# A change to a kernel

A Trainium2 kernel in raw Bass. Each change is traced through the code before it is run; then its result is given, and at the end why.

## The inputs

From the reference program:

~~~python
kernel_name = 'mk_conv_attn_hybrid_d2_conv_nhwc256_r2_eed214'
~~~

The reference program's inputs, by name, type and shape:

~~~text
x: float32 [4, 48, 48, 128]
L0_conv_sin: float32 [48, 48, 16]
L0_conv_cos: float32 [48, 48, 16]
L0_conv_mask: float32 [8, 2304, 2304]
L0_conv_Wq: float32 [128, 128]
L0_conv_bq: float32 [128]
L0_conv_Wk: float32 [128, 128]
L0_conv_bk: float32 [128]
L0_conv_Wv: float32 [128, 128]
L0_conv_bv: float32 [128]
L0_conv_dw_w: float32 [5, 5, 1, 128]
L0_conv_dw_b: float32 [128]
L0_conv_Wo: float32 [128, 128]
L0_conv_bo: float32 [128]
L1_attn_Wq: float32 [128, 128]
L1_attn_bq: float32 [128]
L1_attn_Wk: float32 [128, 128]
L1_attn_bk: float32 [128]
L1_attn_Wv: float32 [128, 128]
L1_attn_bv: float32 [128]
L1_ffn_Wr: float32 [128, 8]
L1_ffn_br: float32 [8]
L1_ffn_W1: float32 [8, 128, 256]
L1_ffn_b1: float32 [8, 256]
L1_ffn_W2: float32 [8, 256, 128]
L1_ffn_b2: float32 [8, 128]
L1_ffn_gamma: float32 [128]
L1_ffn_beta: float32 [128]
~~~

## The kernel

This version passes the check below. Parts that the changes do not touch are left out, as marked.

~~~python
from contextlib import ExitStack
import numpy as np
import concourse.bass as bass
from concourse import mybir
F32 = mybir.dt.float32
BF16 = mybir.dt.bfloat16
ALU = mybir.AluOpType
ACT = mybir.ActivationFunctionType
AX = mybir.AxisListType
P = 128
B, H, W, C = 4, 48, 48, 128
N = H * W
HEADS = 8
D = C // HEADS
TILES = N // P
HT = TILES // 2
GB = 3
GW = GB * P
NG = TILES // GB
CH = 2 * GW
NCH = N // CH
BANK = 512
GROUP = 4
PAD = 2
# ... lines 25 to 31 left out
Q_SLOTS = [0, 0, 0, 1, 1, 2]
# ... lines 33 to 36 left out
FH = FF // P
TOPK = 2
CAPACITY = float(-(-B * N * 1.25 // E))
LOWEST = -3.0e38
def sem_maker(nc, ctx, prefix):
    return lambda name: ctx.enter_context(nc.semaphore(f"{prefix}_{name}"))
def buffers(nc, ctx, prefix):
    def sb(name, shape, dt=F32):
        return ctx.enter_context(nc.sbuf_tensor(f"{prefix}_{name}", shape, dt))
    def ps(name, shape):
        return ctx.enter_context(nc.psum_tensor(f"{prefix}_{name}", shape, F32))
    return sb, ps
def alone(engine):
    engine.nop(nofuse=True)
def cols(b, g):
    return slice(g * b, (g + 1) * b)
# ... lines 53 to 57 left out
def load_first_head(sp, s, K, Q, V_next, b, loaded):
# ... lines 59 to 64 left out
    for part in range(3):
        first, count = Q_SLOTS.index(part), Q_SLOTS.count(part)
# ... lines 67 to 69 left out
def layer0_front(nc, a, s, ident, taps, conv_bias, mask, K, Q, V_first, tail, vpad_home, stored, p3_last):
    with ExitStack() as ctx:
        sb, ps = buffers(nc, ctx, "f")
        sem = sem_maker(nc, ctx, "f")
# ... lines 74 to 78 left out
        V = tail[:, 0:HEADS * TILES * D].rearrange("p (h t d) -> p h t d", h=HEADS, t=TILES)
# ... lines 80 to 82 left out
        weights = sb("weights", [P, 5, C])
        rows = sb("rows", [1, 6, C])
        biases = sb("biases", [P, 6])
# ... lines 86 to 100 left out
        weights_in, mask_in = sem("weights_in"), sem("mask_in")
        angles_in = [sem(f"angles{c}_in") for c in range(NCH)]
        x_first, x_in = sem("x_first"), [sem(f"x{b}_in") for b in range(B)]
        constants, prep, scaled_k, rotated_w = sem("constants"), sem("prep"), sem("scaled_k"), sem("rotated_w")
        small_ready, small_taken = sem("small_ready"), sem("small_taken")
# ... lines 106 to 219 left out
        def _(act):
# ... lines 221 to 223 left out
            def take_v(b, g):
                if g == 0 and b:
                    act.wait_ge(v_stored[b - 1], 16)
                act.wait_ge(vps_ready, use_of(b, g, False) + 1)
                dst = V[:, :, cols(GB, g), :].rearrange("p h t d -> p t h d")
                src = vps_bank(b, place_of(b, g, False))[:, 0:GW].rearrange("p (t h d) -> p t h d", t=GB, h=HEADS)
                act.activation(dst, src, ACT.Copy).then_inc(vps_taken, 1)
            def take_v_image(b, g):
# ... lines 232 to 236 left out
                dst = image[:, PAD + g * rows_of:PAD + (g + 1) * rows_of, PAD:PAD + W]
                src = vps_bank(b, place_of(b, g, True))[:, 0:GW].rearrange("p (h w) -> p h w", w=W)
# ... lines 239 to 335 left out
        def _(dve):
# ... lines 337 to 345 left out
            def aggregate(b):
# ... lines 347 to 350 left out
                dve.scalar_tensor_tensor(out=moments[:, 1:2], in0=mv[:, 0:1], scalar=mv[:, 0:1], in1=mv[:, 1:2],
                                         op0=ALU.mult, op1=ALU.add).then_inc(stats_ready, 1)
            def variance(b):
# ... lines 354 to 356 left out
                dve.tensor_tensor(var[:, :], group[:, 0:1], group[:, 0:1], ALU.mult).then_inc(norm_step, 1)
# ... lines 358 to 361 left out
            def normalise(b):
# ... lines 363 to 365 left out
                dve.tensor_scalar(XT[:, b % X_SLOTS, :], XT[:, b % X_SLOTS, :], group[:, 0:1], rstd[:, :], ALU.subtract, ALU.mult).then_inc(xn_ready, 1)
            def with_cos(u):
# ... lines 368 to 371 left out
                dve.scalar_tensor_tensor(out=wide(t1[:, u % 2, :], 0), in0=bank_pair(2 * u), scalar=biases[:, 2 * m:2 * m + 1],
                                         in1=wide(cosT, c), op0=ALU.add, op1=ALU.mult).then_inc(t1_ready, 1)
            def with_sin(u):
                b, m, c = at(u)
                dve.wait_ge(mm_ready, 2 * u + 2)
                dve.scalar_tensor_tensor(out=bank_pair(2 * u + 1), in0=bank_pair(2 * u + 1), scalar=biases[:, 2 * m + 1:2 * m + 2],
                                         in1=wide(sinT, c), op0=ALU.add, op1=ALU.mult).then_inc(t2_ready, 1)
            def add(u):
# ... lines 380 to 384 left out
                dve.tensor_tensor(wide(rot_sum[:, m, :], c), bank_pair(2 * u + 1), wide(t1[:, u % 2, :], 0), ALU.add).then_inc(sum_ready, 1)
            statistics(0, range(NG))
            aggregate(0)
            dve.wait_ge(weights_in, 16 * 8)
            dve.tensor_scalar(weights[:, 2, :], weights[:, 2, :], D ** -0.5, None, ALU.mult).then_inc(scaled_k, 1)
            dve.tensor_scalar(rows[:, 2, :], rows[:, 2, :], D ** -0.5, None, ALU.mult).then_inc(scaled_k, 1)
            variance(0)
            dve.wait_ge(scaled_k, 2)
            for of in (weights, rows):
                for src_i in (0, 2):
                    src = of[:, src_i, :].rearrange("p (i two) -> p i two", two=2)
                    dst = of[:, src_i + 1, :].rearrange("p (i two) -> p i two", two=2)
# ... lines 397 to 401 left out
            dve.tensor_copy(biases[:, :], small[:, 0:6]).then_inc(small_taken, 1)
            dve.tensor_copy(taps[:, 0:TAPS], small[:, 8:8 + TAPS]).then_inc(small_taken, 1)
            dve.wait_ge(small_taken, 2)
            dve.tensor_tensor(conv_bias[:, :], biases[:, 4:5], biases[:, 5:6], ALU.add).then_inc(small_taken, 1)
# ... lines 406 to 426 left out
def layer0_core(nc, s, ident, taps, mask, K, Q, V_next, PT, tail, vpad, stored, p3_last, first_num, first_in, first_den, den_in):
    with ExitStack() as ctx:
        sb, ps = buffers(nc, ctx, "c")
        sem = sem_maker(nc, ctx, "c")
        S = sb("S", [P, 4, N])
        part_max = sb("part_max", [P, 4, NCH])
        row_max = sb("row_max", [P, 4])
        V = sb("V", [P, B * TILES, 2 * D])
        O = sb("O", [P, 2, B, 2 * P])
        conv = sb("conv", [P, 2, N // 2])
        Sps = ps("Sps", [P, 2, 2, BANK])
        Tps = ps("Tps", [P, 3, BANK])
        Ops = ps("Ops", [P, 2, 2 * P])
# ... lines 440 to 442 left out
        s_ready, s_taken = sem("s_ready"), sem("s_taken")
        max_ready, shifted = sem("max_ready"), sem("shifted")
        t_ready, exp_done, pt_used = sem("t_ready"), sem("exp_done"), sem("pt_used")
        o_taken, o_stored = sem("o_taken"), sem("o_stored")
# ... lines 447 to 465 left out
        S_SLOTS, T_SLOTS, O_SLOTS = 2, 3, 1
        ROW_SLOTS = 4
# ... lines 468 to 470 left out
        def _(sp):
# ... lines 472 to 477 left out
            def load_half(h):
                sp.dma_start(vpad[:, bass.ds((h % 2) * HALF_IN, HALF_IN)],
                             s["vpad_load"][h // 2][:, bass.ds((h % 2) * HALF_OUT, HALF_IN)]).then_inc(vpad_in, 16)
            def store_half(h):
                sp.wait_ge(conv_step, CONV_STEPS * (h + 1))
                alone(sp)
                sp.dma_start(s["conv_store"][h // 2][h % 2], conv[:, bass.ds(h % 2, 1), :].rearrange("p a n -> p (a n)")).then_inc(conv_stored, 16)
            def columns(ip):
                return bass.ds((ip % HEAD_PAIRS) * (2 * P), 2 * P)
            def load_q(ip):
                source = s["q_load"][ip // HEAD_PAIRS][ip % HEAD_PAIRS]
                for part in range(3):
                    first, count = Q_SLOTS.index(part), Q_SLOTS.count(part)
# ... lines 491 to 496 left out
            def store_pair(ip):
                o = O[:, bass.ds(ip % 2, 1), :, :].rearrange("p a b q -> p (a b) q")
                sp.wait_ge(o_stored, 16 * STORES * (ip + 2))
                sp.wait_ge(o_taken, 2 * (ip + 1) + O_SLOTS)
# ... lines 501 to 504 left out
            def step(ip):
# ... lines 506 to 509 left out
                sp.wait_ge(s_taken, ROWS * NCH * (ip + 1) + S_SLOTS)
# ... lines 511 to 546 left out
            def load_first(half, channels):
                sp.dma_start(first_num[channels, half, :, :],
                             s["o_load"][0][channels, :, cols(N // 2, half)]).then_inc(first_in[half], 16)
            sp.wait_ge(s_taken, ROWS * NCH * (PAIRS - 1) + S_SLOTS)
            load_first(0, slice(0, C))
            store_half(HEADS - 1)
            sp.wait_ge(s_taken, ROWS * NCH * PAIRS + S_SLOTS)
# ... lines 554 to 560 left out
        def _(pool):
# ... lines 562 to 565 left out
            with pool.Fori(0, HEADS // 2) as hh:
                for hp in range(2):
# ... lines 568 to 570 left out
                    with pool.Fori(0, ROUNDS) as i:
                        for slot in range(ROW_SLOTS):
                            pool.wait_ge(max_ready, ROW_SLOTS * ((2 * hh + hp) * ROUNDS + i) + slot + 1)
                            alone(pool)
                            pool.tensor_scalar(S[:, slot, :], S[:, slot, :], -1.0, row_max[:, slot:slot + 1],
                                               ALU.mult, ALU.add).then_inc(shifted, 1)
        @block.scalar
        def _(act):
            act.sem_inc(exp_done, T_SLOTS)
            act.sem_inc(o_stored, 2 * 16 * STORES)
            def place_v(h, half, first=False):
# ... lines 582 to 587 left out
                act.activation(V[:, images, 0:D], V_next[:, images, :], ACT.Copy).then_inc(v_placed, 1)
            def exp(ip, b):
                for g, group in enumerate(T_GROUPS):
# ... lines 591 to 595 left out
                    if group is SPLIT:
                        dst = PT[:, b % 2, TILES - 2:TILES, :].rearrange("p k (t q) -> p t k q", t=2)
                        src = Tps[:, g % T_SLOTS, :].rearrange("p (t k q) -> p t k q", t=2, k=2)
                    else:
                        t, first = group[0]
                        dst = PT[:, b % 2, first:first + 4, cols(P, t)]
                        src = Tps[:, g % T_SLOTS, :].rearrange("p (k q) -> p k q", q=P)
                    act.activation(dst, src, ACT.Exp, scale=-1.0).then_inc(exp_done, 1)
            def take_o(ip, p, half):
# ... lines 605 to 608 left out
                act.activation(O[:, bass.ds(p, 1), cols(2, half), :].rearrange("p a b q -> p (a b) q"), Ops[:, :, :],
                               ACT.Copy).then_inc(o_taken, 1)
# ... lines 611 to 641 left out
        def _(dve):
            dve.sem_inc(s_taken, S_SLOTS)
            def conv_tap(ip, k):
# ... lines 645 to 651 left out
                dst = conv[:, bass.ds(h % 2, 1), :].rearrange("p a (h w) -> p (a h) w", w=W)
                dve.scalar_tensor_tensor(out=dst, in0=window[:, :, 0:W], scalar=taps[:, bass.ds(tap, 1)],
                                         in1=dst, op0=ALU.mult, op1=ALU.add).then_inc(conv_step, 1)
            def chunk(ip, p, r, c):
# ... lines 656 to 658 left out
                dve.tensor_tensor_reduce(
# ... lines 660 to 662 left out
                    scale=1.0, scalar=LOWEST, op0=ALU.add, op1=ALU.max,
                    accum_out=part_max[:, r % ROW_SLOTS, c:c + 1]).then_inc(s_taken, 1)
            def row_maximum(ip, r):
                slot = r % ROW_SLOTS
                dve.wait_ge(s_taken, ROWS * NCH * ip + NCH * (r + 1) + S_SLOTS)
                dve.tensor_reduce(row_max[:, slot:slot + 1], part_max[:, slot, :], AX.X, ALU.max).then_inc(max_ready, 1)
# ... lines 669 to 689 left out
        def _(pe):
            pe.sem_inc(t_ready, TG * ROW_SLOTS // 2)
            pe.sem_inc(pt_used, V_GROUPS)
            pe.sem_inc(o_taken, O_SLOTS)
            def scores(ip, p, r, c, first=False):
# ... lines 695 to 700 left out
                pe.wait_ge(s_taken, ROWS * NCH * ip + n + 1)
# ... lines 702 to 715 left out
            def values(ip, half, group):
                if group == 0:
                    pe.wait_ge(o_taken, 2 * ip + half + 1)
                    pe.wait_ge(v_placed, 2 * (ip // HEAD_PAIRS) + half + 1)
                pe.wait_ge(exp_done, TG * (B * ip + 2 * half + (2 if group else 1)) + T_SLOTS)
                for i in V_TILES[group]:
                    j = i % COLS
                    kt, image = i % TILES, i // TILES
                    b = 2 * half + image
                    last = pe.matmul(Ops[32 * j:32 * (j + 1), image, :], V[:, b * TILES + kt, :], PT[:, image, kt, :],
                                     start=kt < COLS, stop=kt >= TILES - COLS)
                last.then_inc(pt_used, 1)
            def pair(ip, p, start=False, end=False):
                for b in range(B):
                    def ahead(i):
                        r, c = 2 * b + LEAD + i // NCH, i % NCH
                        if r < ROWS:
                            scores(ip, p, r, c, first=start)
# ... lines 734 to 765 left out
            for r in range(LEAD):
                for c in range(NCH):
                    scores(0, 0, r, c, first=True)
# ... lines 769 to 776 left out
                values(PAIRS - 1, 1, group)
def layer1_attention(nc, a, s, ident, conv_bias, x1, ln2, ln2T, sums, first_num, first_in, first_den, den_in):
    with ExitStack() as ctx:
        sb, ps = buffers(nc, ctx, "l")
        sem = sem_maker(nc, ctx, "l")
        SEG = N // D
# ... lines 783 to 789 stand in the diff
        inv8 = ln2T[0:HEADS, 3, :]
        PT = ln2T[:, 3, :].rearrange("p (t q) -> p t q", t=TILES)
# ... lines 792 to 806 stand in the diff
        stats = sb("stats", [P, TILES, 6])
        mv = sb("mv", [P, TILES, 2])
        sd = sb("sd", [P, TILES])
        root = sb("root", [P, 1])
        rstd = sb("rstd", [P, TILES])
        part_max = sb("part_max", [P, 2, NG])
# ... lines 813 to 820 left out
        Sps = ps("Sps", [P, 3, BANK])
        Tps = ps("Tps", [P, 3, BANK])
        Ops = ps("Ops", [P, 2, BANK])
        weights_in, constants, small_ready, small_taken = sem("weights_in"), sem("constants"), sem("small_ready"), sem("small_taken")
        half_in, conv_in, x_in = sem("half_in"), sem("conv_in"), sem("x_in")
        inv_stored, inv_in = sem("inv_stored"), sem("inv_in")
# ... lines 827 to 832 stand in the diff
        q_staged, s_ready, s_taken = sem("q_staged"), sem("s_ready"), sem("s_taken")
        max_ready, p_ready, inv_step, row_step = sem("max_ready"), sem("p_ready"), sem("inv_step"), sem("row_step")
        moments_ready, rstd_step, rstd_ready, ln2_ready = sem("moments_ready"), sem("rstd_step"), sem("rstd_ready"), sem("ln2_ready")
# ... lines 836 to 848 stand in the diff
            return O_PREP + (O_PREP + TILES) * b + qt + NG * prep
        block = ctx.enter_context(nc.Block())
        @block.sync
        def _(sp):
            def load_half(i, half):
                sp.dma_start(num[:, :, :], s["o_load"][i][:, :, half * HN:(half + 1) * HN]).then_inc(half_in, 16)
# ... lines 855 to 865 left out
            for i in range(1, B):
# ... lines 867 to 873 left out
                sp.wait_ge(var_ready, i)
                load_x(i)
                store_inverses(i)
                sp.dma_start(z[:, :], s["inv_load"][i].unsqueeze(1).to_broadcast([HEADS, D, N])).then_inc(inv_in, 16)
                sp.wait_ge(half_taken, 2 * i - 1)
                load_half(i, 1)
# ... lines 880 to 885 stand in the diff
                last = pool.tensor_scalar(spread[:, cols(D, h)], ones[:, 0:D], ident[0:HEADS, h:h + 1], None, ALU.mult)
            last.then_inc(constants, 1)
            pool.wait_ge(small_taken, 3)
            pool.memset(power[:, :], -0.5)
            def bias(b):
                pool.wait_ge(x_in, 32 * (b + 1))
                for g in range(NG):
                    last = pool.tensor_tensor(xin[:, cols(GB, g), :], xin[:, cols(GB, g), :], bo_all[:, :, :], ALU.add)
                last.then_inc(x_biased, 1)
            def deviation(n):
                pool.wait_ge(moments_ready, GB * (n + 1))
                pool.tensor_scalar(rstd2[:, cols(GB, n)], moments[:, cols(GB, n), 1:2].rearrange("p t a -> p (t a)"), 1e-5, None,
                                   ALU.add).then_inc(rstd_step, 1)
                pool.wait_ge(rstd_step, n + 1)
                pool.tensor_tensor(rstd2[:, cols(GB, n)], rstd2[:, cols(GB, n)], power[:, :], ALU.pow).then_inc(rstd_ready, 1)
            def normal(n):
                pool.wait_ge(rstd_ready, n + 1)
                for t in tiles_of(n):
                    last = pool.tensor_scalar(ln2[:, t, :], x1[:, t, :], moments[:, t, 0:1], rstd2[:, t:t + 1], ALU.subtract, ALU.mult)
                last.then_inc(ln2_ready, 1)
            bias(0)
            for b in range(B):
                if b + 1 < B:
                    bias(b + 1)
                else:
                    pool.wait_ge(max_ready, TILES * b + 1)
                    for n in range(NG * b):
                        normal(n)
                for n in range(NG * b, NG * (b + 1)):
                    deviation(n)
                    if b == B - 1:
# ... lines 917 to 939 stand in the diff
                    act.activation(ln2T[:, b, cols(GW, g)], Tps[:, g % T_SLOTS, 0:GW], ACT.Copy,
                                   accum_out=sums[:, b, g:g + 1]).then_inc(t_taken, 1)
            BEFORE, BEHIND = range(T_SLOTS), range(T_SLOTS, NG)
            def tile(b, qt, t, last=False, before=None, prepare=()):
                if before is not None:
                    before()
                act.wait_ge(max_ready, TILES * b + qt + 1)
                act.activation(S[:, t, :], S[:, t, :], ACT.Exp, bias=neg_max[:, t:t + 1],
                               accum_out=total[:, t:t + 1]).then_inc(p_ready, 1)
                for step in prepare:
                    step()
                for g in range(NG):
                    if g == 0:
                        act.wait_ge(o_ready, o_at(b, qt, last))
                    act.wait_ge(t_ready, t_at(b, qt, last) + g + 1)
                    act.activation(PT[:, cols(GB, g), :], Tps[:, g % T_SLOTS, 0:GW].rearrange("p (t q) -> p t q", t=GB),
                                   ACT.Copy).then_inc(t_taken, 1)
# ... lines 957 to 976 stand in the diff
            for qt in range(TILES):
                if qt in TO_EXPERTS:
                    tile(B - 1, qt, qt % 2, last=True, before=normal_part(qt, BEFORE), prepare=[normal_part(qt, BEHIND)])
                else:
                    tile(B - 1, qt, qt % 2, last=True)
        @block.tensor
        def _(pe):
            pe.wait_ge(weights_in, 16 * 8)
            pe.wait_ge(constants, 1)
            for i in range(2):
# ... lines 987 to 992 stand in the diff
                if g >= S_SLOTS:
# ... lines 994 to 999 stand in the diff
                for g in range(NG):
                    if first and g % (NG // 2) == 0:
                        pe.wait_ge(first_z, g // (NG // 2) + 1)
                    pe.wait_ge(o_taken, n + g + 1)
                    for k in range(GB):
                        tokens = first_num[:, g // (NG // 2), 0, cols(P, (g % (NG // 2)) * GB + k)] if first else z[:, cols(P, g * GB + k)]
                        last = pe.matmul(Ops[:, g % 2, cols(P, k)], tokens, weights[:, 0, :], start=True, stop=True)
                    last.then_inc(o_ready, 1)
            def transpose_ln(i, n):
                for g in range(NG):
                    pe.wait_ge(ln_ready, NG * i + g + 1)
                    pe.wait_ge(t_taken, n + g + 1)
                    for k in range(GB):
                        last = pe.transpose(Tps[:, g % T_SLOTS, cols(P, k)], ln[:, g * GB + k, :], ident[:, :])
                    last.then_inc(t_ready, 1)
            def transpose_normal(b, n):
                for g in range(NG):
                    pe.wait_ge(ln2_ready, NG * b + g + 1)
                    pe.wait_ge(t_taken, n + g + 1)
# ... lines 1019 to 1043 stand in the diff
                n = t_at(b, qt, last)
                def values(g):
                    if g == 0:
# ... lines 1047 to 1053 stand in the diff
                pe.wait_ge(p_ready, TILES * b + qt + 1)
                for g in range(NG):
                    pe.wait_ge(t_taken, n + g + 1)
                    for k in range(GB):
                        block_t = pe.transpose(Tps[:, g % T_SLOTS, cols(P, k)], S[:, t, cols(P, g * GB + k)], ident[:, :])
                    block_t.then_inc(t_ready, 1)
                    if g == 2 and last_scores is not None:
                        scores(*last_scores, groups=HELD)
                    if g > 1:
                        values(g - 2)
                values(NG - 2)
                values(NG - 1)
            def projected(t_after, o_after):
                pe.wait_ge(t_taken, t_after + T_SLOTS)
# ... lines 1068 to 1086 stand in the diff
                        prepare[qt]()
# ... lines 1088 to 1094 stand in the diff
            for qt in range(TILES):
                if qt in TO_EXPERTS:
                    transpose_normal(TO_EXPERTS.index(qt), t_at(B - 1, qt, last=True, after=False))
                following = (B - 1, qt + 1, (qt + 1) % 2) if qt + 1 < TILES else None
                if following is not None:
                    scores(*following, groups=FIRST)
                attend(B - 1, qt, qt % 2, last=True, last_scores=following)
        @block.vector
        def _(dve):
            def image(i, lo, hi):
                return x1[:, bass.ds(i * TILES + lo, hi - lo), :]
            def row(i, t):
                return x1[:, bass.ds(i * TILES + t, 1), :].rearrange("p t c -> p (t c)")
            def invert(i):
                dve.wait_ge(den_in, 16 * (i + 1))
                for x in (0, 2):
                    last = dve.tensor_tensor(den[:, x, :], den[:, x, :], den[:, x + 1, :], ALU.add)
                last.then_inc(den_step, 1)
                dve.wait_ge(den_step, 2 * i + 1)
                dve.tensor_tensor(den_sum[:, :], den[:, 0, :], den[:, 2, :], ALU.add).then_inc(den_step, 1)
                dve.wait_ge(den_step, 2 * i + 2)
                dve.reciprocal(den_sum[:, :], den_sum[:, :]).then_inc(inv_ready, 1)
            def sum_half(i, half):
                dve.wait_ge(half_in, 16 * (2 * i + half - 1))
                for x in (0, 2):
                    last = dve.tensor_tensor(num[:, x, :], num[:, x, :], num[:, x + 1, :], ALU.add)
                last.then_inc(sum_step, 1)
                dve.wait_ge(sum_step, 4 * i + 2 * half - 3)
                dve.tensor_tensor(num[:, 0, :], num[:, 0, :], num[:, 2, :], ALU.add).then_inc(sum_step, 1)
            def finish_half(i, half):
# ... lines 1125 to 1128 left out
                dve.tensor_tensor(z[:, part], num[:, 0, :], z[:, part], ALU.mult).then_inc(half_taken, 1)
# ... lines 1130 to 1132 left out
                last = dve.scalar_tensor_tensor(out=z[:, part], in0=z[:, part], scalar=conv_bias[:, :], in1=conv[:, part],
                                                op0=ALU.add, op1=ALU.add)
                if half == 1:
                    last.then_inc(z_ready, 1)
            def sum_first_pairs(half):
                dve.wait_ge(first_in[half], 16 * (half + 1))
                for x in (0, 2):
                    last = dve.tensor_tensor(first_num[:, half, x, :], first_num[:, half, x, :], first_num[:, half, x + 1, :], ALU.add)
                last.then_inc(first_sum, 1)
            def sum_first(half):
                dve.wait_ge(first_sum, half + 1)
                dve.tensor_tensor(first_num[:, half, 0, :], first_num[:, half, 0, :], first_num[:, half, 2, :], ALU.add).then_inc(first_sum, 1)
            def finish_first(half):
                dve.wait_ge(first_sum, half + 3)
                for k in range(NG // 2):
                    g = half * (NG // 2) + k
                    part = first_num[:, half, 0, cols(GW, k)]
                    dve.wait_ge(wide_ready, g + 1)
                    dve.tensor_tensor(part, Sps[:, g % S_SLOTS, 0:GW], part, ALU.mult).then_inc(wide_taken, 1)
# ... lines 1152 to 1155 left out
                dve.scalar_tensor_tensor(out=part, in0=part, scalar=conv_bias[:, :], in1=conv[:, cols(HN, half)],
                                         op0=ALU.add, op1=ALU.add).then_inc(first_z, 1)
            def group_statistics(g):
                dve.wait_ge(o_taken, g + 1 + O_SLOTS)
# ... lines 1160 to 1168 left out
            def take_projected(i, n, first=False):
                dve.wait_ge(x_biased, i + 1)
                for g in range(NG):
                    dve.wait_ge(o_ready, n + g + 1)
                    alone(dve)
                    dve.tensor_tensor(image(i, g * GB, (g + 1) * GB), Ops[:, g % 2, 0:GW].rearrange("p (t c) -> p t c", t=GB),
                                      xin[:, cols(GB, g), :], ALU.add).then_inc(o_taken, 1)
                    if first and g > 1:
                        group_variances(g - 2)
                    if first and g:
                        group_statistics(g - 1)
            def statistics(i, n):
                dve.wait_ge(o_taken, n + NG + O_SLOTS)
# ... lines 1182 to 1191 left out
            def normalise(i, first=False):
                dve.wait_ge(sd_ready, i + 1)
                dve.reciprocal(rstd[:, :], sd[:, :]).then_inc(ln_step, 2 if first else 1)
                dve.wait_ge(ln_step, 2 * i + 2)
                alone(dve)
                for g in range(NG):
                    for t in tiles_of(g):
                        last = dve.tensor_scalar(ln[:, t, :], row(i, t), mv[:, t, 0:1], rstd[:, t:t + 1], ALU.subtract, ALU.mult)
                    last.then_inc(ln_ready, 1)
            def take_v(i, n):
# ... lines 1202 to 1208 stand in the diff
            def take_scores(b, qt, t, free):
                for g in range(NG):
                    if g == 0 and free is not None:
# ... lines 1212 to 1218 stand in the diff
                dve.wait_ge(p_ready, TILES * b + qt + 1)
                dve.reciprocal(inv_total[:, t:t + 1], total[:, t:t + 1]).then_inc(inv_step, 1)
            def take_row(b, qt, t, last=False):
                dve.wait_ge(inv_step, TILES * b + qt + 1)
                dve.wait_ge(o_ready, o_at(b, qt, last) + 1)
                alone(dve)
                dve.scalar_tensor_tensor(out=row(b, qt), in0=Ops[:, t, 0:C], scalar=inv_total[:, t:t + 1], in1=row(b, qt),
                                         op0=ALU.mult, op1=ALU.add).then_inc(o_taken, 1)
            def row_statistics(b, qt, last=False):
                dve.wait_ge(o_taken, o_at(b, qt, last) + 1 + O_SLOTS)
# ... lines 1229 to 1235 left out
                dve.tensor_copy(moments[:, bass.ds(b * TILES + qt, 1), :].rearrange("p t c -> p (t c)"), row_moments[:, :]).then_inc(moments_ready, 1)
# ... lines 1237 to 1239 left out
            dve.sem_inc(o_taken, O_SLOTS)
            dve.sem_inc(s_taken, S_SLOTS)
            sum_first_pairs(0)
            invert(0)
            sum_first_pairs(1)
            sum_first(0)
            sum_first(1)
            dve.wait_ge(small_ready, 1)
# ... lines 1248 to 1254 stand in the diff
            take_projected(0, 0, first=True)
            group_variances(NG - 2)
# ... lines 1257 to 1267 stand in the diff
                    TO_V: lambda: take_v(b + 1, o_at(b, TO_V, after=False)),
                }
                behind = {
                    0: lambda: invert(b + 1),
                    1: lambda: sum_half(b + 1, 0),
                    3: lambda: finish_half(b + 1, 0),
                    5: lambda: sum_half(b + 1, 1),
                    6: lambda: finish_half(b + 1, 1),
                    8: lambda: statistics(b + 1, o_at(b, PROJECT, after=False)),
# ... lines 1277 to 1279 left out
                for qt in range(TILES):
                    t = qt % 2
                    if qt in before:
                        take_row(b, qt - 1, 1 - t)
                        before[qt]()
                        row_statistics(b, qt - 1)
                    if qt + 1 < TILES:
                        take_scores(b, qt + 1, 1 - t, t_at(b, qt))
                    else:
                        take_scores(b + 1, 0, 0, t_at(b, qt))
                    if qt + 2 < TILES:
# ... lines 1291 to 1297 stand in the diff
                    if qt in behind:
                        behind[qt]()
                    if qt and qt not in before:
                        take_values(b, qt - 1, 1 - t)
                take_values(b, TILES - 1, 1)
            def last_tile(qt, t, ahead=2, values=True):
                if ahead:
                    take_scores(B - 1, qt + 1, 1 - t, t_at(B - 1, qt, True))
# ... lines 1306 to 1317 left out
def layer1_ffn(nc, a, s, ident, x1, ln, lnT, sums, out):
    with ExitStack() as ctx:
        sb, ps = buffers(nc, ctx, "e")
        sem = sem_maker(nc, ctx, "e")
# ... lines 1322 to 1350 left out
        hid = sb("hid", [P, 2, HK, GW])
# ... lines 1352 to 1354 left out
        T_SLOTS, Y_SLOTS = 4, 2
        Hps = ps("Hps", [P, HK, BANK])
        Yps = ps("Yps", [P, T_SLOTS, BANK])
        weights_in, small_in, constants, small_ready, small_taken = sem("weights_in"), sem("small_in"), sem("constants"), sem("small_ready"), sem("small_taken")
# ... lines 1359 to 1367 left out
        def _(sp):
# ... lines 1369 to 1373 left out
            sp.dma_start(W1[:, :, :], a["W1"].rearrange("e p f -> p e f")).then_inc(weights_in, 16)
            sp.dma_start(W2[:, :, :].rearrange("p e (h d) -> p e h d", h=FH), a["W2"].rearrange("e (h p) d -> p e h d", p=P)).then_inc(weights_in, 16)
            sp.dma_start(b2[:, :, :], a["b2"].unsqueeze(0).to_broadcast([P, E, C])).then_inc(weights_in, 16)
# ... lines 1377 to 1382 left out
        def _(pool):
# ... lines 1384 to 1393 left out
            for n in range(GROUPS):
                pool.wait_ge(y_moments, n + 1)
                pool.tensor_scalar(yrstd[:, n % 2, :], ymv[:, n % 2, :, 1:2].rearrange("p t a -> p (t a)"), 1e-5, None, ALU.add).then_inc(rstd_step, 1)
# ... lines 1397 to 1399 left out
        def _(act):
            for g in range(0, NG, 2):
                act.wait_ge(t_ready, g + 1)
                act.activation(lnT[:, B - 1, cols(GW, g)], Yps[:, g % T_SLOTS, 0:GW], ACT.Copy,
                               accum_out=sums[:, B - 1, g:g + 1]).then_inc(t_taken_act, 1)
            act.wait_ge(route_dve, 2)
            act.activation(r[:, 1, :], r[:, 0, :], ACT.Exp, bias=rc[:, 0:1], accum_out=rc[:, 1:2]).then_inc(route_act, 1)
            act.wait_ge(route_dve, 9)
            act.activation(r[:, 6, :], r[:, 5, :], ACT.Exp, bias=rc[:, 3:4], accum_out=rc[:, 4:5]).then_inc(route_act, 1)
# ... lines 1409 to 1411 left out
            act.wait_ge(small_taken, 3)
            for n in range(GROUPS):
# ... lines 1414 to 1418 left out
                for i in range(HK):
                    act.wait_ge(h_ready, HK * n + i + 1)
                    act.activation(hid[:, n % 2, i, :], Hps[:, i, 0:GW], ACT.Gelu,
                                   bias=b1[:, bass.ds(expert[i // FH], 1), i % FH:i % FH + 1].rearrange("p e n -> p (e n)")).then_inc(h_taken, 1)
        @block.tensor
        def _(pe):
            for g in range(NG):
                if g >= T_SLOTS:
                    pe.wait_ge(t_taken_dve if g % 2 else t_taken_act, (g - T_SLOTS) // 2 + 1)
# ... lines 1428 to 1434 left out
            pe.transpose(Hps[:, 2, 0:E * FH], b1_rows[:, :], ident[0:E * FH, 0:E * FH]).then_inc(small_ready, 1)
# ... lines 1436 to 1444 left out
            pe.wait_ge(small_taken, 3)
            def hidden(n):
# ... lines 1447 to 1449 left out
                for i in range(HK):
                    if n:
                        pe.wait_ge(h_taken, HK * (n - 1) + i + 1)
                    pe.matmul(Hps[:, i, 0:GW], w1s[:, b % 2, i // FH, cols(P, i % FH)],
                              lnT[:, b, cols(GW, g)], start=True, stop=True).then_inc(h_ready, 1)
# ... lines 1455 to 1472 left out
        def _(dve):
            for g in range(1, NG, 2):
                dve.wait_ge(t_ready, g + 1)
                dve.tensor_scalar(lnT[:, B - 1, cols(GW, g)], Yps[:, g % T_SLOTS, 0:GW], 1.0, None, ALU.mult, ALU.add,
                                  accum_out=sums[:, B - 1, g:g + 1]).then_inc(t_taken_dve, 1)
            dve.wait_ge(small_ready, 1)
            dve.tensor_copy(gamma[:, :], Hps[:, 0, 0:C]).then_inc(small_taken, 1)
            dve.tensor_copy(beta[:, 0, :], Hps[:, 1, 0:C]).then_inc(small_taken, 1)
            dve.tensor_copy(b1[:, :, :].rearrange("p e h -> p (e h)"), Hps[:, 2, 0:E * FH]).then_inc(small_taken, 1)
# ... lines 1482 to 1532 left out
            dve.wait_ge(weights_in, 16 * 3)
            def select(b):
# ... lines 1535 to 1542 left out
                dve.tensor_scalar(b2s[:, b % 2, 0, :], b2[:, bass.ds(expert[0], 1), :].rearrange("p e n -> p (e n)"),
                                  sel[:, b, TOPK:TOPK + 1], None, ALU.mult).then_inc(half_bias, 1)
                dve.wait_ge(half_bias, 2 * b + 1)
                dve.scalar_tensor_tensor(out=b2s[:, b % 2, 0, :], in0=b2[:, bass.ds(expert[1], 1), :].rearrange("p e n -> p (e n)"),
                                         scalar=sel[:, b, TOPK + 1:TOPK + 2], in1=b2s[:, b % 2, 0, :],
                                         op0=ALU.mult, op1=ALU.add).then_inc(half_bias, 1)
            def base(b):
                dve.wait_ge(half_bias, 2 * (b + 1))
                image = ln[:, cols(TILES, b), :]
                dve.tensor_tensor(image, image, b2s[:, b % 2, :, :].to_broadcast([P, TILES, C]), ALU.add).then_inc(base_ready, 1)
            def residual(b):
                image = x1[:, cols(TILES, b), :]
                dve.tensor_tensor(image, image, beta[:, :, :].to_broadcast([P, TILES, C]), ALU.add).then_inc(res_ready, 1)
            def close(n):
# ... lines 1557 to 1560 left out
                dve.tensor_tensor(tok, Yps[:, n % Y_SLOTS, 0:GW].rearrange("p (t c) -> p t c", t=GB), tok, ALU.add).then_inc(y_taken, 1)
# ... lines 1562 to 1609 left out
def hybrid(nc, a, out):
# ... lines 1611 to 1646 left out
    with ExitStack() as ctx:
        ident = ctx.enter_context(nc.sbuf_tensor("ident", [P, P], F32))
        taps = ctx.enter_context(nc.sbuf_tensor("taps", [P, TAP_SLOTS], F32))
        conv_bias = ctx.enter_context(nc.sbuf_tensor("conv_bias", [P, 1], F32))
        ln2 = ctx.enter_context(nc.sbuf_tensor("mask_tiles", [P, B * TILES, C], F32))
# ... lines 1652 to 1655 left out
        first_in = [ctx.enter_context(nc.semaphore(f"first{half}_in")) for half in range(2)]
# ... lines 1657 to 1660 left out
        PT = stages12.enter_context(nc.sbuf_tensor("c_PT", [P, 2, TILES, 2 * P], F32))
# ... lines 1662 to 1670 left out
        ln2T = ctx.enter_context(nc.sbuf_tensor("ln2T", [P, B, N], F32))
        sums = ctx.enter_context(nc.sbuf_tensor("sums", [P, B, NG], F32))
# ... lines 1673 to 1700 left out
~~~

## The check

Each version is built for the chip and then run in the instruction-level simulator with its race detector on. The run must end, and the outputs must be finite and agree with the reference within bounds. A version can fail by a data race, a semaphore race, a deadlock, NaN or inf, wrong values, a read of memory that it has not written, or a refusal by the build. The simulator fills memory that was never written with NaN and refuses most reads of bytes that still belong to an earlier tile.

## Change 1, to the kernel above

~~~diff
--- before.py
+++ after.py
@@ -783,7 +783,6 @@
         HN = N // 2
         num = ln2[:, 0:2 * TILES, :].rearrange("p t c -> p (t c)").rearrange("p (j n) -> p j n", j=4)
         z = ln2[:, 2 * TILES:3 * TILES, :].rearrange("p t c -> p (t c)")
-        lnT = ln2[:, 3 * TILES:4 * TILES, :].rearrange("p t c -> p (t c)")
         conv = ln2T[:, 0, :]
         xin = ln2T[:, 1, :].rearrange("p (t c) -> p t c", t=TILES)
         ln = ln2T[:, 2, :].rearrange("p (t c) -> p t c", t=TILES)
@@ -792,15 +791,19 @@
         den = first_den
         den_sum = sb("den_sum", [P, SEG])
         qT = sb("qT", [P, 2 * N])
-        kT = sb("kT", [P, 2 * N])
-        v = sb("v", [P, 2 * TILES, C])
+        lnT = sb("lnT", [P, 2 * N])
+        v = sb("v", [P, 2 * TILES, C + 1])
+        turned = sb("turned", [P, 2 * C])
+        query = sb("query", [P, C + 1])
+        value = sb("value", [P, C + 1])
+        bq_wide = sb("bq_wide", [P, C])
         q_tile = sb("q_tile", [P, 2, P])
         S = sb("S", [P, 2, N])
-        weights = sb("weights", [P, 4, C])
+        weights = sb("weights", [P, 3, C])
         rows = sb("rows", [1, 4, C])
         biases = sb("biases", [P, 2])
         bo_all = sb("bo_all", [P, GB, C])
-        bv_all = sb("bv_all", [P, GB, C])
+        bv_all = sb("bv_all", [P, GB, C + 1])
         ones = sb("ones", [HEADS, P])
         spread = sb("spread", [HEADS, C])
         eps = sb("eps", [P, 1])
@@ -827,6 +830,8 @@
         den_step, inv_ready, sum_step, half_taken, z_ready = sem("den_step"), sem("inv_ready"), sem("sum_step"), sem("half_taken"), sem("z_ready")
         x_biased = sem("x_biased")
         first_stats = sem("first_stats")
+        turned_ready, turned_taken, bq_spread, joined_ready, joined_taken = (
+            sem("turned_ready"), sem("turned_taken"), sem("bq_spread"), sem("joined_ready"), sem("joined_taken"))
         first_sum, inv8_in, wide_ready, wide_taken, first_z = sem("first_sum"), sem("inv8_in"), sem("wide_ready"), sem("wide_taken"), sem("first_z")
         ln_step, var_ready, sd_ready, ln_ready = sem("ln_step"), sem("var_ready"), sem("sd_ready"), sem("ln_ready")
         t_ready, t_taken, o_ready, o_taken = sem("t_ready"), sem("t_taken"), sem("o_ready"), sem("o_taken")
@@ -836,13 +841,13 @@
         S_SLOTS = T_SLOTS = 3
         O_SLOTS = 2
         S_USES = NG * TILES
-        PROJECT, TRANSPOSE, TO_Q, TO_K, TO_V = 8, 11, 12, 13, 14
-        T_PREP, O_PREP = 3 * NG, 2 * NG
+        PROJECT, TRANSPOSE, TO_Q, TO_V = 8, 11, 12, 14
+        T_PREP, O_PREP = 2 * NG, 2 * NG
         TO_EXPERTS = (5, 8, 11)
         def t_at(b, qt, last=False, after=True):
             if last:
                 return T_PREP + (T_PREP + NG * TILES) * b + NG * (qt + sum(qt >= x if after else qt > x for x in TO_EXPERTS))
-            prep = sum(qt >= x if after else qt > x for x in (TRANSPOSE, TO_Q, TO_K))
+            prep = sum(qt >= x if after else qt > x for x in (TRANSPOSE, TO_Q))
             return T_PREP + (T_PREP + NG * TILES) * b + NG * (qt + prep)
         def o_at(b, qt, last=False, after=True):
             prep = 0 if last else sum(qt >= x if after else qt > x for x in (PROJECT, TO_V))
@@ -880,6 +885,7 @@
         @block.gpsimd
         def _(pool):
             pool.memset(ones[:, :], 1.0).then_inc(constants, 1)
+            pool.memset(bq_wide[:, :], 1.0).then_inc(bq_spread, 1)
             pool.memset(eps[:, :], 1e-5).then_inc(constants, 1)
             pool.wait_ge(constants, 2)
             for h in range(HEADS):
@@ -917,23 +923,24 @@
                         normal(n)
         @block.scalar
         def _(act):
-            for i, w in enumerate(("Wo0", "Wq1", "Wk1", "Wv1")):
+            for i, w in enumerate(("Wo0", "Wq1", "Wk1")):
                 act.dma_start(weights[:, i, :], a[w]).then_inc(weights_in, 16)
+            act.dma_start(value[:, 0:C], a["Wv1"]).then_inc(weights_in, 16)
             for i, w in enumerate(("bo0", "bq1", "bk1", "bv1")):
                 act.dma_start(rows[:, i, :], a[w].rearrange("(a n) -> a n", a=1)).then_inc(weights_in, 16)
             def deviations(i):
                 act.wait_ge(var_ready, i + 1)
                 act.activation(sd[:, :], mv[:, :, 1:2].rearrange("p t a -> p (t a)"), ACT.Sqrt, bias=eps[:, :]).then_inc(sd_ready, 1)
-            def take_transposes(n, groups=range(NG)):
+            def take_transposes(n, i, groups=range(NG)):
                 for g in groups:
                     act.wait_ge(t_ready, n + g + 1)
-                    act.activation(lnT[:, cols(GW, g)], Tps[:, g % T_SLOTS, 0:GW], ACT.Copy).then_inc(t_taken, 1)
-            def take_projection(n, i, m):
+                    act.activation(lnT[:, bass.ds((i % 2) * N + g * GW, GW)], Tps[:, g % T_SLOTS, 0:GW], ACT.Copy).then_inc(t_taken, 1)
+            def take_queries(n, i):
                 for g in range(NG):
                     act.wait_ge(t_ready, n + g + 1)
                     alone(act)
-                    act.activation((qT, kT)[m][:, bass.ds((i % 2) * N + g * GW, GW)], Tps[:, g % T_SLOTS, 0:GW], ACT.Identity,
-                                   bias=biases[:, m:m + 1]).then_inc(t_taken, 1)
+                    act.activation(qT[:, bass.ds((i % 2) * N + g * GW, GW)], Tps[:, g % T_SLOTS, 0:GW], ACT.Identity,
+                                   bias=query[:, C:C + 1]).then_inc(t_taken, 1)
             def take_normal(b, n, groups):
                 for g in groups:
                     act.wait_ge(t_ready, n + g + 1)
@@ -957,20 +964,30 @@
             act.sem_inc(t_taken, T_SLOTS)
             act.wait_ge(constants, 2)
             act.activation(root[:, :], eps[:, :], ACT.Sqrt, bias=eps[:, :])
+            act.wait_ge(turned_ready, 1)
+            act.activation(turned[:, :], Ops[:, 0, 0:2 * C], ACT.Copy).then_inc(turned_taken, 1)
+            act.wait_ge(bq_spread, 1)
+            act.wait_ge(small_taken, 1)
+            act.activation(bq_wide[:, :], bq_wide[:, :], ACT.Copy, scale=biases[:, 0:1]).then_inc(bq_spread, 1)
+            act.wait_ge(joined_ready, 1)
+            act.activation(query[:, :], Ops[:, 1, 0:C + 1], ACT.Copy).then_inc(joined_taken, 1)
+            act.activation(value[:, C:C + 1], Ops[:, 1, C + 1:C + 2], ACT.Copy).then_inc(joined_taken, 1)
+            for k in range(GB):
+                last = act.activation(bv_all[:, k, C:C + 1], Ops[:, 1, C + 2:C + 3], ACT.Copy)
+            last.then_inc(joined_taken, 1)
             act.wait_ge(small_taken, 3)
             deviations(0)
-            take_transposes(0)
-            take_projection(NG, 0, 0)
-            take_projection(2 * NG, 0, 1)
+            take_transposes(0, 0)
+            act.wait_ge(joined_taken, 3)
+            take_queries(NG, 0)
             for b in range(B - 1):
                 prepare = {
                     TRANSPOSE - 1: [lambda: deviations(b + 1)],
-                    TRANSPOSE: [lambda: take_transposes(t_at(b, TRANSPOSE, after=False), BEHIND)],
-                    TO_Q: [lambda: take_projection(t_at(b, TO_Q, after=False), b + 1, 0)],
-                    TO_K: [lambda: take_projection(t_at(b, TO_K, after=False), b + 1, 1)],
+                    TRANSPOSE: [lambda: take_transposes(t_at(b, TRANSPOSE, after=False), b + 1, BEHIND)],
+                    TO_Q: [lambda: take_queries(t_at(b, TO_Q, after=False), b + 1)],
                 }
                 for qt in range(TILES):
-                    before = (lambda: take_transposes(t_at(b, TRANSPOSE, after=False), BEFORE)) if qt == TRANSPOSE else None
+                    before = (lambda: take_transposes(t_at(b, TRANSPOSE, after=False), b + 1, BEFORE)) if qt == TRANSPOSE else None
                     tile(b, qt, qt % 2, before=before, prepare=prepare.get(qt, ()))
             def normal_part(qt, groups):
                 return lambda: take_normal(TO_EXPERTS.index(qt), t_at(B - 1, qt, last=True, after=False), groups)
@@ -987,6 +1004,17 @@
                 pe.matmul(Tps[:, 0, i:i + 1], rows[0:1, 1 + i, :], ones[0:1, 0:1], start=True, stop=True)
             pe.matmul(Tps[:, 1, 0:C], ones[0:1, :], rows[0:1, 0, :], start=True, stop=True)
             pe.matmul(Tps[:, 1, C:2 * C], ones[0:1, :], rows[0:1, 3, :], start=True, stop=True).then_inc(small_ready, 1)
+            for m in range(2):
+                last = pe.transpose(Ops[:, 0, cols(C, m)], weights[:, 1 + m, :], ident[:, :])
+            last.then_inc(turned_ready, 1)
+            pe.wait_ge(turned_taken, 1)
+            pe.wait_ge(small_taken, 1)
+            pe.wait_ge(bq_spread, 2)
+            wq_turned, wk_turned = turned[:, 0:C], turned[:, C:2 * C]
+            pe.matmul(Ops[:, 1, 0:C], wq_turned, wk_turned, start=True, stop=True)
+            pe.matmul(Ops[:, 1, C:C + 1], wk_turned, biases[:, 0:1], start=True, stop=True)
+            pe.matmul(Ops[:, 1, C + 1:C + 2], wq_turned, biases[:, 1:2], start=True, stop=True)
+            pe.matmul(Ops[:, 1, C + 2:C + 3], bq_wide[:, :], biases[:, 1:2], start=True, stop=True).then_inc(joined_ready, 1)
             pe.wait_ge(constants, 3)
             pe.wait_ge(inv8_in, 16)
             for g in range(NG):
@@ -994,6 +1022,7 @@
                     pe.wait_ge(wide_taken, g - S_SLOTS + 1)
                 pe.matmul(Sps[:, g % S_SLOTS, 0:GW], spread[:, :], inv8[:, cols(GW, g)], start=True, stop=True).then_inc(wide_ready, 1)
             pe.wait_ge(small_taken, 3)
+            pe.wait_ge(joined_taken, 3)
             def project(i, n, first=False):
                 if not first:
                     pe.wait_ge(z_ready, i)
@@ -1019,25 +1048,24 @@
                     for k in range(GB):
                         last = pe.transpose(Tps[:, g % T_SLOTS, cols(P, k)], ln2[:, (NG * b + g) * GB + k, :], ident[:, :])
                     last.then_inc(t_ready, 1)
-            def to_q_or_k(m, n, first=False):
-                if first:
-                    pe.wait_ge(t_taken, n + T_SLOTS)
+            def to_q(i, n):
+                pe.wait_ge(t_taken, n + T_SLOTS)
                 for g in range(NG):
                     pe.wait_ge(t_taken, n + g + 1)
-                    pe.matmul(Tps[:, g % T_SLOTS, 0:GW], weights[:, 1 + m, :], lnT[:, cols(GW, g)],
+                    pe.matmul(Tps[:, g % T_SLOTS, 0:GW], query[:, 0:C], lnT[:, bass.ds((i % 2) * N + g * GW, GW)],
                               start=True, stop=True).then_inc(t_ready, 1)
-            def to_v(n):
+            def to_v(i, n):
                 for g in range(NG):
                     pe.wait_ge(o_taken, n + g + 1)
                     for k in range(GB):
-                        last = pe.matmul(Ops[:, g % 2, cols(P, k)], lnT[:, cols(P, g * GB + k)], weights[:, 3, :],
+                        last = pe.matmul(Ops[:, g % 2, cols(C + 1, k)], lnT[:, bass.ds((i % 2) * N + (g * GB + k) * P, P)], value[:, :],
                                          start=True, stop=True)
                     last.then_inc(o_ready, 1)
             def scores(b, qt, t, groups=range(NG)):
                 pe.wait_ge(q_staged, TILES * b + qt + 1)
                 for g in groups:
                     pe.wait_ge(s_taken, S_USES * b + NG * qt + g + 1)
-                    pe.matmul(Sps[:, g % S_SLOTS, 0:GW], q_tile[:, t, :], kT[:, bass.ds((b % 2) * N + g * GW, GW)],
+                    pe.matmul(Sps[:, g % S_SLOTS, 0:GW], q_tile[:, t, :], lnT[:, bass.ds((b % 2) * N + g * GW, GW)],
                               start=True, stop=True).then_inc(s_ready, 1)
             FIRST, HELD = range(NG - 1), range(NG - 1, NG)
             def attend(b, qt, t, last=False, last_scores=None):
@@ -1047,7 +1075,7 @@
                         pe.wait_ge(o_taken, o_at(b, qt, last) + 1)
                     pe.wait_ge(t_taken, n + g + 1 + T_SLOTS)
                     for kt in range(g * GB, (g + 1) * GB):
-                        product = pe.matmul(Ops[:, t, 0:C], PT[:, kt, :], v[:, bass.ds((b % 2) * TILES + kt, 1), :].rearrange("p t c -> p (t c)"),
+                        product = pe.matmul(Ops[:, t, 0:C], PT[:, kt, :], v[:, (b % 2) * TILES + kt, 0:C],
                                             start=kt == 0, stop=kt == TILES - 1)
                     if g == NG - 1:
                         product.then_inc(o_ready, 1)
@@ -1068,19 +1096,17 @@
                 pe.wait_ge(o_taken, o_after + O_SLOTS)
             project(0, 0, first=True)
             transpose_ln(0, 0)
-            to_q_or_k(0, NG, first=True)
-            to_q_or_k(1, 2 * NG)
+            to_q(0, NG)
+            to_v(0, NG)
             pe.wait_ge(t_taken, T_PREP + T_SLOTS)
             scores(0, 0, 0)
-            to_v(NG)
             pe.wait_ge(o_taken, O_PREP + O_SLOTS)
             for b in range(B - 1):
                 prepare = {
                     PROJECT: lambda: project(b + 1, o_at(b, PROJECT, after=False)),
                     TRANSPOSE: lambda: transpose_ln(b + 1, t_at(b, TRANSPOSE, after=False)),
-                    TO_Q: lambda: to_q_or_k(0, t_at(b, TO_Q, after=False), first=True),
-                    TO_K: lambda: to_q_or_k(1, t_at(b, TO_K, after=False)),
-                    TO_V: lambda: to_v(o_at(b, TO_V, after=False)),
+                    TO_Q: lambda: to_q(b + 1, t_at(b, TO_Q, after=False)),
+                    TO_V: lambda: to_v(b + 1, o_at(b, TO_V, after=False)),
                 }
                 for qt in range(TILES):
                     if qt in prepare:
@@ -1088,7 +1114,7 @@
                     if qt + 1 < TILES:
                         following = (b, qt + 1, (qt + 1) % 2)
                     else:
-                        projected(t_at(b, TO_K), o_at(b, TO_V))
+                        projected(t_at(b, TO_Q), o_at(b, TO_V))
                         following = (b + 1, 0, 0)
                     scores(*following, groups=FIRST)
                     attend(b, qt, qt % 2, last_scores=following)
@@ -1202,7 +1228,8 @@
                 for g in range(NG):
                     dve.wait_ge(o_ready, n + g + 1)
                     alone(dve)
-                    dve.tensor_tensor(v[:, bass.ds((i % 2) * TILES + g * GB, GB), :], Ops[:, g % 2, 0:GW].rearrange("p (t c) -> p t c", t=GB),
+                    dve.tensor_tensor(v[:, bass.ds((i % 2) * TILES + g * GB, GB), :],
+                                      Ops[:, g % 2, 0:GB * (C + 1)].rearrange("p (t c) -> p t c", t=GB),
                                       bv_all[:, :, :], ALU.add).then_inc(o_taken, 1)
             def stage(b, qt, t):
                 dve.tensor_copy(q_tile[:, t, :], qT[:, bass.ds((b % 2) * N + qt * P, P)]).then_inc(q_staged, 1)
@@ -1212,7 +1239,8 @@
                         dve.wait_ge(t_ready, free)
                     dve.wait_ge(s_ready, S_USES * b + NG * qt + g + 1)
                     dve.tensor_scalar(S[:, t, cols(GW, g)], Sps[:, g % S_SLOTS, 0:GW],
-                                      1.0, None, ALU.mult, ALU.max, accum_out=part_max[:, t, g:g + 1]).then_inc(s_taken, 1)
+                                      v[:, (b % 2) * TILES + qt, C:C + 1], None, ALU.add, ALU.max,
+                                      accum_out=part_max[:, t, g:g + 1]).then_inc(s_taken, 1)
                 dve.wait_ge(s_taken, S_USES * b + NG * (qt + 1) + S_SLOTS)
                 dve.tensor_reduce(neg_max[:, t:t + 1], part_max[:, t, :], AX.X, ALU.max, negate=True).then_inc(max_ready, 1)
             def invert_total(b, qt, t):
@@ -1248,7 +1276,7 @@
             dve.tensor_copy(biases[:, :], Tps[:, 0, 0:2]).then_inc(small_taken, 1)
             for dst, src in ((bo_all, Tps[:, 1, 0:C]), (bv_all, Tps[:, 1, C:2 * C])):
                 for k in range(GB):
-                    last = dve.tensor_copy(dst[:, k, :], src)
+                    last = dve.tensor_copy(dst[:, k, 0:C], src)
                 last.then_inc(small_taken, 1)
             finish_first(0)
             finish_first(1)
@@ -1257,11 +1285,13 @@
             group_statistics(NG - 1)
             group_variances(NG - 1)
             normalise(0, first=True)
+            dve.wait_ge(joined_taken, 3)
+            take_v(0, NG)
             dve.wait_ge(t_taken, T_PREP + T_SLOTS)
             stage(0, 0, 0)
             stage(0, 1, 1)
+            dve.wait_ge(o_taken, O_PREP + O_SLOTS)
             take_scores(0, 0, 0, None)
-            take_v(0, NG)
             for b in range(B - 1):
                 before = {
                     PROJECT: lambda: take_projected(b + 1, o_at(b, PROJECT, after=False)),
@@ -1291,7 +1321,7 @@
                         stage(b, qt + 2, t)
                     else:
                         if qt + 2 == TILES:
-                            dve.wait_ge(t_taken, t_at(b, TO_K, after=False) + T_SLOTS)
+                            dve.wait_ge(t_taken, t_at(b, TO_Q + 1, after=False) + T_SLOTS)
                             alone(dve)
                         stage(b + 1, qt + 2 - TILES, t)
                     invert_total(b, qt, t)
~~~

### Trace

1. Hunks, in order.
- Aliases: the old `lnT`, a view of `ln2` tiles 54..71, goes.
- Buffers: `kT` becomes `lnT` [P, 2N]; `v` and `bv_all` gain a column; `turned`, `query`, `value` and `bq_wide` are new; `weights` shrinks to 3.
- Five semaphores are added.
- `TO_K` goes, `T_PREP` becomes 2*NG, and `t_at` counts two preparations.
- Pool: a memset of `bq_wide`.
- ACT: `Wv1` is loaded into `value`; copies of `turned`, `bq_wide`, `query`, `value` and `bv_all`; new take functions.
- PE: transposes and four products in `Ops`; `to_q`, `to_v`, and `scores` reading `lnT`.
- DVE: 129-wide `take_v`, a pointer scalar in `take_scores`, reordered start, a new `t_taken` threshold.

2. Does the algebra hold? A matmul gives lhsT.T @ rhs. With `wq_turned` = Wq^T and `wk_turned` = Wk^T, `Ops[:, 1, 0:C]` is Wq Wk^T. `to_q` uses it as stationary, giving Wk Wq^T x^T. Column C is `wk_turned`.T @ bq = Wk bq, added as the Identity bias. So qT = Wk(Wq^T x + bq), and its product with `lnT` is q·(Wk^T x). The missing term is q·bk = x·(Wq bk) + bq·bk. Column C+1 is Wq bk, copied to `value[:, C:C+1]`. `bq_wide` holds bq per partition across 128 columns, so column C+2 is bq·bk on every partition. `take_v` adds the two in column 128 of `v`, which is indexed by token. `take_scores` for tile qt reads `v[:, (b % 2) * TILES + qt, C:C+1]`: query tokens on the partitions. Correct. `biases` columns 0 and 1 come from `rows` 1 and 2, bq1 and bk1.

3. Startup waits. `weights_in`: three weights, `value` and four rows make 8 increments, and PE waits 128. PE posts `small_ready`, transposes weights 1 and 2 into Ops bank 0, and posts `turned_ready`. ACT copies, posting `turned_taken`. DVE reaches `small_ready` after waits on first-pair and den loads and on its own earlier steps only, so `small_taken` 1 arrives without PE's later work. ACT waits `bq_spread` 1 (Pool's memset) and `small_taken` 1, scales `bq_wide`, and makes `bq_spread` 2. PE waits for all three and multiplies. ACT waits `joined_ready`, then posts `joined_taken` 1, 2, 3. No cycle closes. `bq_spread` has two incrementers, but ACT's follows its wait on Pool's.

4. PSUM in the startup. Could ACT read Ops bank 1 while PE writes it? After `joined_ready`, PE writes only Sps until `pe.wait_ge(joined_taken, 3)`, which stands before `project`. Bank 0 is read only before `turned_taken`, and PE's next write there is in `project`. DVE reads Tps banks 0 and 1 then, not Ops. Each product has `start=True`, and by the Trainium skill's PSUM page that clears bits over the bank, not data. None of these columns accumulates across matmuls, so nothing is lost.

5. Are the new operands written before use? `query` and `value` column C: PE waits `joined_taken` 3. ACT reads its own `query[:, C:C+1]` as bias after `act.wait_ge(joined_taken, 3)`. `bv_all` columns 0..127 come from DVE, column 128 from ACT; DVE waits `joined_taken` 3 before `take_v(0, NG)`. The ACT Copy takes a [P,1] SBUF scale, which the Trainium skill's ScalarE page allows for the instruction. The `tensor_scalar` pointer scalar is a legal [P,1] fp32 operand.

6. Shapes. `to_v` writes 3 × 129 = 387 columns in a 512-column bank, offsets 0, 516 and 1032 bytes, 4-byte aligned. `value` is [128,129]. `take_v` views 0:387 as t=3, c=129, matching `bv_all` and three tiles of `v`. PE reads `v[..., 0:C]`, [128,128].

7. Counts with NG = 6. First image: transposes 0..5, queries 6..11, T_PREP = 12. `to_q(0, 6)` waits `t_taken` 9, which is three initial plus six copies, so all of `lnT` is present. `to_v(0, 6)` waits `o_taken` 7 at g=0: two initial plus five projected groups taken, and bank 0 last held group 4. DVE's `take_v` waits `o_ready` 7..12 after the six projections. DVE then waits `t_taken` 15, stages, and waits `o_taken` 14 = 6+6+2. PE waits 15, scores, then waits 14. DVE takes v before staging, and PE issues `to_v` before scores: the orders agree.

8. Middle trip, b=0. Relative to the 12-group base, `t_at(0, 11, after=False)` is 66: transposes 66..71, attend 11 72..77, `to_q` at 78..83, attend 12 84..89. ACT's `tile(11)` takes three transposes before the Exp and three behind it; `tile(12)` takes queries behind its Exp. Same order as PE. `to_q`'s first wait requires all takes below 78, hence the whole next `lnT`. At qt=17, `projected(t_at(b, TO_Q), ...)` requires takes through 83. `stage` at qt=16 waits `t_at(b, 13, after=False)`, i.e. 90: one attend tile later than needed, but already due by then. The period 2*6+108 matches T_PREP + NG*TILES for b=1, 2 and for the last image.

9. `lnT` halves: can ACT overwrite keys still being read? Writes for b+1 go to half (b+1)%2, last read by `scores(b-1, 17)`, `to_q` and `to_v` of b-1. The write waits `t_ready` from transposes PE issues at qt 11 of b, later in its order; the tensor page states matmuls complete in program order. For b=2 the write is image 3 into half 1, while half 0 is being scored. Clear.

10. The moved read on DVE: the VectorE page says an immediate pointer-scalar read after write on the same engine can be stale. For image 0, `dve.wait_ge(o_taken, O_PREP + O_SLOTS)` closes it. For b+1, `take_scores(b + 1, 0, ...)` runs at qt=17 behind `s_ready`, whose matmul follows PE's `projected`, waiting `o_at(b, TO_V) + O_SLOTS`, all six `take_v` groups. Rewriting that column at the next qt=14 of a same-parity image follows DVE's own `s_taken` wait in `take_scores`.

11. Removing the `ln2` alias only drops accesses, so Pool's `normal` meets fewer readers. The `weights` indices printed are 0..2. No printed line still names `kT` or `TO_K`. SBUF grows by 1024+516+516+512+144+12-512 = 2212 bytes per partition; the total cannot be formed, since some buffer lines are left out.

12. Weighing. No printed line fails. The riskiest new access is the pointer scalar from `v`, closed by the `o_taken` wait at the start and by `projected` afterwards. What remains is space and unseen names. The forecast is a pass.

Verdict before the run: it passes the check (chance of passing: 84 in 100).

### Result

The version passed the check. It also gave the right result on a Trainium2 chip.

## Why change 1 passed

A near version failed with a data race:

~~~text
PsumBankConflict: PSUM bank conflict (core 0): DVE READ(l_Ops) and the earlier PE WRITE(l_Ops) both use PSUM bank 6, partitions 0-31, and nothing orders them: the earlier instruction is PE instruction #19884 and engine DVE is only synchronized with PE instructions through #19881.
Prior Instruction I-9155 :  PE Matmult out=[dt.float32@l_Ops_set+258:[[1024, 128], [1, 129]]] in=[dt.float32@l_value_set:[[129, 128], [1, 129]], dt.float32@l_lnT_set+2560:[[4608, 128], [1, 128]]] start_tensor_calc=True stop_tensor_calc=True tile_size=(128, 128) tile_position=(0, 0)  update:S[l_o_ready]++1
[cut]
~~~

From that version to this one:

~~~diff
--- before.py
+++ after.py
@@ -842,5 +842,5 @@
         O_SLOTS = 2
         S_USES = NG * TILES
-        PROJECT, TRANSPOSE, TO_Q, TO_V = 8, 11, 12, 13
+        PROJECT, TRANSPOSE, TO_Q, TO_V = 8, 11, 12, 14
         T_PREP, O_PREP = 2 * NG, 2 * NG
         TO_EXPERTS = (5, 8, 11)
~~~

The place that could most easily break is the refill of `Ops` at the top of `to_v`. Its guard `pe.wait_ge(o_taken, n + g + 1)` counts `O_SLOTS` = 2 initial increments, so it proves that all results up to the second-last are taken. It assumes that neighbouring results alternate banks.

`attend` writes `Ops[:, t, 0:C]` with t = qt % 2, and `to_v` starts at `g % 2` = 0. With `TO_V` = 14 the last two results are qt 12 (bank 0) and qt 13 (bank 1); at g = 0 the wait proves qt 12 taken. Six groups keep the alternation for qt 14.

In the near version `TO_V` is 13. The result just before is qt 12, in the same bank 0, while the wait proves only qt 11 taken. The message fits: the PE write has `l_Ops_set+258` (k = 2, 2 × 129) and `l_lnT_set+2560` (2304 + 256), hence g = 0 of an odd image (1 or 3), in PSUM bank 6. The DVE read is likely `take_row` of qt 12, reading `Ops[:, t, 0:C]`; its instruction is not printed. The deciding count comes from the code; that two engines may not touch one bank × quadrant together is on the Trainium skill's PSUM page.

The trace in hindsight. The forecast was right. Step 7 came closest: it ran the `o_taken` wait and the bank for `to_v(0, 6)`, where the previous user of bank 0 is projected group 4. Step 8 ran a middle trip for `t_taken` only, so `to_v` at qt 14 and the evenness of `TO_V` were never tested; step 10 used `TO_V` only for the column that DVE reads. Step 11 left the SBUF total open because buffer lines are left out; the result settles that the kernel builds, and the chip run gave the right result.

To carry over. When a preparation that shares a two-slot PSUM buffer is placed among tiles that pick their slot by parity, check that its first bank is the one freed by the use two back, as the wait count assumes, at each insertion point and not only at the start.
